# A change to a kernel

A Trainium2 kernel in Tile. Each change is traced through the code before it is run; then its result is given, and at the end why.

## The inputs

From the reference program:

~~~python
kernel_name = 'mk_recurrent_d1_jaxref_r2_9a3359'
_drawn_inputs = setup_inputs
def setup_inputs(seed: int=0):
    np.random.seed(seed)
    _w = jnp.asarray
    def _L0_attn_setup():
        import jax, jax.numpy as jnp
        import numpy as np
        D_MODEL = 512
        N_HEADS = 16
        D_K = D_MODEL // N_HEADS
        WINDOW = 256
        NEG_INF = -1e+30
        key = jax.random.key(seed)
        ks = jax.random.split(key, 9)
        d = D_MODEL
        scale = 0.02
        return {'x': jax.random.normal(ks[0], (1, 1024, d), dtype=jnp.float32), 'Wq': jax.random.normal(ks[1], (d, d), dtype=jnp.float32) * scale, 'bq': jax.random.normal(ks[2], (d,), dtype=jnp.float32) * scale, 'Wk': jax.random.normal(ks[3], (d, d), dtype=jnp.float32) * scale, 'bk': jax.random.normal(ks[4], (d,), dtype=jnp.float32) * scale, 'Wv': jax.random.normal(ks[5], (d, d), dtype=jnp.float32) * scale, 'bv': jax.random.normal(ks[6], (d,), dtype=jnp.float32) * scale, 'Wo': jax.random.normal(ks[7], (d, d), dtype=jnp.float32) * scale, 'bo': jax.random.normal(ks[8], (d,), dtype=jnp.float32) * scale}
    _L0_attn_in = _L0_attn_setup()
    def _L0_ffn_setup():
        import jax, jax.numpy as jnp
        import numpy as np
        MAX_VAL = 100.0
        key = jax.random.key(seed)
        k1, k2, k3 = jax.random.split(key, 3)
        B, S, D_IN, D_OUT = (4, 4096, 512, 512)
        x = jax.random.normal(k1, (B, S, D_IN), dtype=jnp.float32)
        weights = jax.random.normal(k2, (D_OUT, D_IN), dtype=jnp.float32)
        scale = jnp.ones((D_OUT,), dtype=jnp.float32)
        bias = jax.random.normal(k3, (D_OUT,), dtype=jnp.float32)
        return {'x': x, 'weights': weights, 'scale': scale, 'bias': bias}
    _L0_ffn_in = _L0_ffn_setup()
    _d = {'L0_attn_x': _L0_attn_in['x'], 'L0_attn_Wq': _L0_attn_in['Wq'], 'L0_attn_bq': _L0_attn_in['bq'], 'L0_attn_Wk': _L0_attn_in['Wk'], 'L0_attn_bk': _L0_attn_in['bk'], 'L0_attn_Wv': _L0_attn_in['Wv'], 'L0_attn_bv': _L0_attn_in['bv'], 'L0_attn_Wo': _L0_attn_in['Wo'], 'L0_attn_bo': _L0_attn_in['bo'], 'L0_ffn_weights': _L0_ffn_in['weights'], 'L0_ffn_scale': _L0_ffn_in['scale'], 'L0_ffn_bias': _L0_ffn_in['bias']}
    _x0 = _d['L0_attn_x']
    _d['L0_attn_x'] = jax.random.normal(jax.random.fold_in(jax.random.key(seed), 1), (8, 1024, 512), dtype=_x0.dtype)
    del _x0
    return _d
def setup_inputs(seed=0):
    import zlib
    import numpy as np
    out = dict(_drawn_inputs(seed))
    spreads = {'L0_ffn_scale': (1.0, 0.2)}
    factors = {'L0_attn_bq': 22.212, 'L0_attn_bk': 64.0, 'L0_ffn_bias': 3.253}
    for name, (base, spread) in spreads.items():
        noise = np.random.default_rng([zlib.crc32(name.encode()), seed]).standard_normal(out[name].shape)
        drawn = base * np.exp(spread * noise) if base else spread * noise
        out[name] = jnp.asarray(drawn.astype(out[name].dtype))
    for name, factor in factors.items():
        out[name] = (out[name] * factor).astype(out[name].dtype)
    return out
~~~

## The kernel

This version passes the check below.

~~~python
import math
from contextlib import ExitStack
import concourse.bass as bass
import concourse.tile as tile
from concourse import mybir
from concourse.masks import make_identity
from concourse._compat import with_exitstack
F32 = mybir.dt.float32
F32R = mybir.dt.float32r
BF16 = mybir.dt.bfloat16
AF = mybir.ActivationFunctionType
ALU = mybir.AluOpType
AX = mybir.AxisListType
P = 128
B = 8
L = 1024
D = 512
H = 16
DK = D // H
WINDOW = 256
NT = L // P
NC = D // P
NH = P // DK
HALF = 512
EPS = 1e-5
MAX_VAL = 100.0
MASKED = -1e30
LOWEST = -3.0e38
SCALE = 1.0 / math.sqrt(DK)
NW = L // WINDOW
MT = P // NW
assert MT == 32 and DK == 32 and NW == 4
S_QUADS = [
    [(4, 0, 512)],
    [(5, 0, 512)],
    [(6, 0, 512)],
    [(7, 0, 512)],
    [(7, 512, 1024)],
    [(4, 512, 640), (6, 512, 896)],
    [(5, 512, 768), (1, 0, 256)],
    [(3, 0, 512)],
    [(0, 0, 128), (2, 0, 384)],
]
T_QUADS = [
    [(1, 0, 0)],
    [(1, 1, 0)],
    [(1, 2, 0)],
    [(1, 3, 0)],
    [(1, 4, 0)],
    [(1, 5, 128), (1, 7, 384)],
    [(1, 6, 256), (0, 2, 256)],
    [(0, 0, 0)],
    [(0, 1, 128), (0, 3, 384)],
]
NQ = len(T_QUADS)
assert NQ == len(S_QUADS)
FIRST = {1: 0, 0: 6}
LAST = {1: 6, 0: 8}
TOTAL = {1: 0, 0: 7}
@with_exitstack
def tile_gated_window_attention(
    ctx: ExitStack,
    tc: tile.TileContext,
    x: bass.AP,
    wq: bass.AP,
    bq: bass.AP,
    wk: bass.AP,
    bk: bass.AP,
    wv: bass.AP,
    bv: bass.AP,
    wo: bass.AP,
    bo: bass.AP,
    fw: bass.AP,
    fscale: bass.AP,
    fbias: bass.AP,
    out: bass.AP,
):
    nc = tc.nc
    PSUM = bass.MemoryType.PSUM
    def pool(name, bufs, **kw):
        return ctx.enter_context(tc.tile_pool(name=name, bufs=bufs, **kw))
    const = pool("const", 1)
    xpool = pool("xpool", 5)
    xres = pool("xres", 3)
    seq = pool("seq", 2)
    vpool = pool("vpool", 12)
    qk = pool("qk", 3)
    heads = pool("heads", 6)
    probs = pool("probs", 2)
    total = pool("total", 1)
    tmp = pool("tmp", 5)
    parts = pool("parts", 1)
    rows_p = pool("rows", 1)
    small = pool("small", 4)
    spill = pool("spill", 2, space=bass.MemoryType.DRAM)
    ps_q = pool("ps_q", 1, space=PSUM)
    ps_a = pool("ps_a", 2, space=PSUM)
    ps_t = pool("ps_t", 2, space=PSUM)
    ctx.enter_context(tc.manual_schedule())
    def head_rows(h):
        return slice(h * DK, (h + 1) * DK)
    def bank(name, dtype=F32, n=512):
        return ps_t.tile([P, n], dtype, tag="bank", name=name)
    def temp(name):
        return tmp.tile([P, D], F32, tag="tmp", name=name)
    def tokens(a, b, it):
        return a[b].rearrange("(w m) d -> m w d", w=NW)[it * MT : (it + 1) * MT]
    xt = {}
    def load_x(b, it, queue=nc.sync):
        where, tag = (vpool, "v") if (b, it // 4) == (0, 1) else (xpool, "x")
        t = where.tile([P, D], F32, tag=tag, name=f"x_{b}_{it}")
        queue.dma_start(t, tokens(x, b, it))
        xt[b, it] = t
    staged = {}
    def fetch_weight(name, src, tiles, queues):
        staged[name] = [t[:, o, :] for t in tiles for o in range(t.shape[1])]
        n = D // len(tiles)
        for i, t in enumerate(tiles):
            queues[i % len(queues)].dma_start(t, src[i * n : (i + 1) * n, :].rearrange("(o p) d -> p o d", p=P))
    def chunks(where, tag, name):
        t = where.tile([P, NC, D], F32, tag=tag, name=name)
        return [t[:, 0:2, :], t[:, 2:4, :]]
    for it in range(4):
        load_x(0, it, (nc.sync, nc.scalar)[it % 2])
        if it == 1:
            fetch_weight("wk", wk, chunks(probs, "p", "wk_st"), [nc.sync, nc.scalar])
    bias_r = temp("bias_r")[0 : 3 * NC, 0:P]
    for i, src in enumerate((bq, bk, bv)):
        nc.sync.dma_start(bias_r[i * NC : (i + 1) * NC, :], src.rearrange("(c p) -> c p", p=P))
    bias_c = const.tile([P, 3 * NC], F32, name="bias_c")
    bq_c, bk_c, bv_c = (bias_c[:, i * NC : (i + 1) * NC] for i in range(3))
    for it in range(4, NT):
        load_x(0, it)
    fetch_weight("wq", wq, chunks(probs, "p", "wq_st"), [nc.sync])
    fetch_weight("wv", wv, chunks(total, "total1", "wv_st"), [nc.sync])
    fetch_weight("fw", fw, chunks(total, "total0", "fw_st"), [nc.sync])
    rows = {}
    for name, src in (("fscale", fscale), ("fbias", fbias), ("bo", bo)):
        t = const.tile([P, D], F32, name=f"{name}_r")
        nc.sync.dma_start(t, src.partition_broadcast(P))
        rows[name] = t
    fetch_weight(
        "wo", wo,
        [heads.tile([P, 1, D], F32, tag="a0", name=f"wo_st_{o}") for o in range(NC)], [nc.sync],
    )
    ident = const.tile([P, P], F32, name="ident")
    make_identity(nc, ident)
    identb = const.tile([P, P], BF16, name="identb")
    neg_half = const.tile([P, 4], F32, name="neg_half")
    nc.gpsimd.memset(neg_half, -0.5)
    ones = const.tile([P, DK], F32, name="ones")
    nc.gpsimd.memset(ones, 1.0)
    neg1 = const.tile([P, P], BF16, name="neg1")
    nc.gpsimd.memset(neg1, -1.0)
    after = const.tile([P, P], BF16, name="after")
    place_of = const.tile([P, P], BF16, name="place_of")
    stage = temp("stage")[:, 0:P]
    nc.gpsimd.memset(after, 0.0)
    nc.gpsimd.memset(stage, 0.0)
    for h in range(NH):
        own = after[h * MT : (h + 1) * MT, :].rearrange("r (m w) -> r m w", w=NW)
        nc.gpsimd.affine_select(
            out=own, in_=own, compare_op=ALU.is_ge, fill=MASKED, base=0,
            pattern=[[-1, MT], [0, NW]], channel_multiplier=1,
        )
    def more_constants():
        nc.vector.tensor_copy(identb, ident)
        for h in range(NH):
            own = slice(h * MT, (h + 1) * MT)
            nc.vector.tensor_copy(
                stage[own, :].rearrange("r (m w) -> r m w", w=NW),
                ident[own, own].unsqueeze(2).to_broadcast([MT, MT, NW]),
            )
        nc.vector.tensor_copy(place_of, stage)
    class Work:
        def __init__(
            self, cost, run, split=None, edge=False, late=False, ready=None, turn=False,
            opens=False, closes=False, slow=False,
        ):
            self.cost, self.run, self.split = cost, run, split
            self.edge, self.late, self.turn = edge or turn, late, turn
            self.opens, self.closes, self.slow = opens, closes, closes and slow
            self.ready = ready or (lambda: True)
            self.early = False
    wT, turned = {}, set()
    copies = [0]
    def evacuate(dst, src):
        copies[0] += 1
        if copies[0] % 2:
            nc.vector.tensor_copy(dst, src)
        else:
            nc.scalar.copy(dst, src)
    def turn_weight(name):
        def turn(c):
            if c == 0:
                wT[name] = const.tile(
                    [P, NC, D], F32R if name == "fw" else F32, name=f"{name}T"
                )
            dst = wT[name]
            if name == "wk":
                if c == 0:
                    staged["quad"] = ps_q.tile([P, NH, 512], F32, tag="quad", name="wkT")
                ps = staged["quad"][:, c, :]
            else:
                ps = bank(f"{name}T_{c}")
            for o in range(NC):
                nc.tensor.transpose(
                    ps[:, o * P : (o + 1) * P], staged[name][o][:, c * P : (c + 1) * P], ident
                )
            if name == "fw":
                sg = temp(f"sign_{c}")
                nc.vector.tensor_scalar(sg, ps, 0.0, 2.0, ALU.is_ge, ALU.mult)
                nc.vector.tensor_scalar(dst[:, c, :], sg, -1.0, None, ALU.add)
            elif name == "wo":
                nc.scalar.mul(dst[:, c, :], ps, 0.5)
                turned.add(("wo", c))
            elif name == "wk":
                staged["copy", c] = lambda: (
                    nc.vector.tensor_copy(dst[:, c, :], ps) if c % 2
                    else nc.scalar.copy(dst[:, c, :], ps)
                )
            else:
                evacuate(dst[:, c, :], ps)
        return [lambda c=c: turn(c) for c in range(NC)]
    xnT, scaled, normed = {}, set(), set()
    def norm_work(b, half):
        its = range(4 * half, 4 * half + 4)
        mv, rstd, shift_by = {}, {}, {}
        def stats(i, it):
            if i == 0:
                mv[0] = small.tile([P, 4, 2], F32, tag="mv", name=f"mv_{b}_{half}")
            st = small.tile([P, 6], F32, tag="st", name=f"st_{b}_{it}")
            nc.vector.bn_stats(st, xt[b, it])
            nc.vector.bn_aggr(mv[0][:, i, :], st)
        def scale(lo=0, hi=4):
            if lo == 0:
                rstd[0] = small.tile([P, 4], F32, tag="rstd", name=f"rstd_{b}_{half}")
            r = rstd[0][:, lo:hi]
            nc.gpsimd.tensor_scalar(r, mv[0][:, lo:hi, 1], EPS, None, ALU.add)
            nc.gpsimd.tensor_tensor(r, r, neg_half[:, lo:hi], ALU.pow)
            if b == 0:
                return
            shift_by[0] = small.tile([P, 4], F32, tag="nmr", name=f"nmr_{b}_{half}")
            scaled.add((b, half))
            nc.gpsimd.tensor_tensor(shift_by[0], mv[0][:, :, 0], rstd[0], ALU.mult)
            nc.gpsimd.tensor_scalar(shift_by[0], shift_by[0], -1.0, None, ALU.mult)
        def normalise(i, it):
            x = xt[b, it]
            normed.add((b, it))
            if b == 0:
                nc.vector.tensor_scalar(
                    x, x, mv[0][:, i, 0:1], rstd[0][:, i : i + 1], ALU.subtract, ALU.mult
                )
                return
            nc.scalar.activation(
                x, x, AF.Identity, bias=shift_by[0][:, i : i + 1], scale=rstd[0][:, i : i + 1]
            )
        def turn(i, it):
            if (b, half) not in xnT:
                xnT[b, half] = seq.tile([P, NC, HALF], F32, tag="xnT", name=f"xnT_{b}_{half}")
            turned.add((b, it))
            ps = bank(f"xnT_ps_{b}_{it}")
            x = xt.pop((b, it))
            normed.discard((b, it))
            for c in range(NC):
                nc.tensor.transpose(ps[:, c * P : (c + 1) * P], x[:, c * P : (c + 1) * P], ident)
            nc.scalar.copy(
                xnT[b, half][:, :, i * P : (i + 1) * P], ps.rearrange("p (c t) -> p c t", c=NC)
            )
        return (
            [lambda i=i, it=it: stats(i, it) for i, it in enumerate(its)],
            scale,
            [lambda i=i, it=it: normalise(i, it) for i, it in enumerate(its)],
            [lambda i=i, it=it: turn(i, it) for i, it in enumerate(its)],
        )
    def xn_cols(b, it):
        return xnT[b, it // 4][:, :, (it % 4) * P : (it % 4 + 1) * P]
    vt, qt, kt, gd = {}, {}, {}, {}
    def product(name, pairs, cost, after, ready=None, slow=False):
        hold = []
        n = len(pairs)
        def chunk(i, lo=0, hi=512):
            if i == 0 and lo == 0:
                hold.append(bank(name))
            lhsT, rhs = pairs[i]()
            for q in range(NH):
                cols = head_rows(q)
                nc.tensor.matmul(
                    hold[0][cols, lo:hi], lhsT=lhsT[:, cols], rhs=rhs[:, lo:hi],
                    start=(i == 0 and lo == 0), stop=(i == n - 1), skip_group_check=True,
                )
            if i == n - 1 and hi == 512:
                after(hold[0])
        def work(i):
            def piece(lo, hi, split=None):
                return Work(
                    (hi - lo) / 512 * cost, lambda: chunk(i, lo, hi), split, ready=ready,
                    opens=i == 0 and lo == 0, closes=i == n - 1 and hi == 512, slow=slow,
                )
            def split(part):
                at = min(max(64 * math.ceil(part / cost * 8 - 0.3), 192), 320)
                return [piece(0, at), piece(at, 512)]
            return piece(0, 512, split)
        return [work(i) for i in range(n)]
    def values_work(b, it):
        def after(ps):
            vt[b, it] = vpool.tile([P, D], F32, tag="v", name=f"v_{b}_{it}")
            nc.scalar.copy(vt[b, it], ps)
        return product(
            f"v_ps_{b}_{it}",
            [(lambda c=c: (xn_cols(b, it)[:, c, :], wT["wv"][:, c, :])) for c in range(NC)],
            0.86,
            after,
            lambda: (b, it) in turned,
        )
    def heads_work(b, g, half, which):
        w, bias, into = {"q": ("wq", bq_c, qt), "k": ("wk", bk_c, kt)}[which]
        def after(ps):
            if (b, g) not in into:
                into[b, g] = qk.tile([P, L], F32, tag=which, name=f"{which}_{b}_{g}")
            nc.scalar.activation(
                into[b, g][:, half * HALF : (half + 1) * HALF], ps, AF.Identity,
                bias=bias[:, g : g + 1], scale=1.0,
            )
        return product(
            f"{which}_ps_{b}_{g}_{half}",
            [
                (lambda c=c: (wT[w][:, c, g * P : (g + 1) * P], xnT[b, half][:, c, :]))
                for c in range(NC)
            ],
            0.86,
            after,
            lambda: all((b, half * 4 + i) in turned for i in range(4)),
        )
    def gate_work(b, it, plain=False):
        part, y, t = {}, {}, {}
        def split():
            src = xn_cols(b, it)
            for i in range(2):
                part[i] = parts.tile([P, NC, P], F32R, tag=f"x{i}", name=f"x{i}_{b}_{it}", bufs=2)
            nc.scalar.copy(part[0], src)
            nc.gpsimd.tensor_tensor(part[1], src, part[0].bitcast(F32), ALU.subtract)
        def after(ps):
            y[0] = temp(f"y_{b}_{it}")
            nc.vector.tensor_tensor(ps, ps, rows["fscale"], ALU.mult)
            nc.vector.tensor_tensor(y[0], ps, rows["fbias"], ALU.add)
            nc.gpsimd.tensor_scalar(y[0], y[0], MAX_VAL, -MAX_VAL, ALU.min, ALU.max)
        def squash():
            t[0] = temp(f"t_{b}_{it}")
            nc.scalar.activation(t[0], y[0], AF.Tanh, scale=0.5)
        def finish():
            nc.vector.scalar_tensor_tensor(t[0], t[0], 1.0, y[0], ALU.add, ALU.mult)
            if b not in gd:
                gd[b] = spill.tile([NT, P, D], F32, tag="g", name=f"g_{b}")
            nc.sync.dma_start(gd[b][it], t[0])
        squash = Work(0, squash, ready=lambda: 0 in y)
        finish = Work(0, finish, ready=lambda: 0 in t)
        hold = []
        def passes(i):
            if i == 0:
                hold.append(bank(f"y_ps_{b}_{it}"))
            for c in range(NC):
                nc.tensor.matmul(
                    hold[0], lhsT=part[i][:, c, :], rhs=wT["fw"][:, c, :],
                    start=(i == 0 and c == 0), stop=(i == 1 and c == NC - 1),
                )
            if i:
                after(hold[0])
        def both():
            passes(0)
            passes(1)
        if plain:
            main = product(
                f"y_ps_{b}_{it}",
                [(lambda c=c: (xn_cols(b, it)[:, c, :], wT["fw"].bitcast(F32)[:, c, :]))
                 for c in range(NC)],
                0.86,
                after,
                slow=True,
            )
            return None, main, squash, finish
        halves = [
            Work(1.0, lambda: passes(0), edge=True, ready=lambda: bool(part), opens=True),
            Work(1.0, lambda: passes(1), ready=lambda: bool(hold), closes=True, slow=True),
        ]
        main = Work(
            2.0, both, lambda _: halves, edge=True, ready=lambda: bool(part),
            opens=True, closes=True, slow=True,
        )
        split = Work(0, split, ready=lambda: (b, it) in turned)
        return split, [main], squash, finish
    mt = const.tile([P, NT, P], BF16, name="mt")
    nc.gpsimd.memset(mt, 0.0)
    pm = const.tile([P, 2, NT, NH], F32, name="pm")
    nc.gpsimd.memset(pm, LOWEST)
    shift = {}
    def quad(name):
        return ps_q.tile([P, NH, 512], F32, tag="quad", name=name)
    def maxima_quad(b, g, n):
        sc = quad(f"s_{b}_{g}_{n}")
        at, masked = 0, []
        for i, lo, hi in S_QUADS[n]:
            at += hi - lo
            if lo <= i * P < hi:
                masked.append(at // P - 1)
        if masked:
            step = max(masked[-1] - masked[0], 1)
            for h in range(NH):
                rows_h = after[head_rows(h), :].unsqueeze(1)
                nc.tensor.matmul(
                    sc[:, h, :].rearrange("p (a t) -> p a t", t=P)[:, masked[0] :: step, :],
                    lhsT=place_of[head_rows(h), :],
                    rhs=rows_h.to_broadcast([MT, len(masked), P]),
                    start=True,
                    stop=False,
                    skip_group_check=True,
                )
        at = 0
        for i, lo, hi in S_QUADS[n]:
            w = hi - lo
            for h in range(NH):
                nc.tensor.matmul(
                    sc[:, h, at : at + w],
                    lhsT=qt[b, g][head_rows(h), i * P : (i + 1) * P],
                    rhs=kt[b, g][head_rows(h), lo:hi],
                    start=(at == 0 and not masked),
                    stop=True,
                    skip_group_check=True,
                )
            at += w
        at = 0
        for i, lo, hi in S_QUADS[n]:
            w = hi - lo
            nc.vector.tensor_reduce(
                pm[:, 0 if lo == 0 else 1, i, :], sc[:, :, at : at + w], AX.X, ALU.max
            )
            at += w
    def shift_parts(half):
        its = slice(half * 4, half * 4 + 4)
        m = small.tile([P, 4, NH, 4], F32, tag="m", name="m", bufs=2)
        part = mt.rearrange("p i (h r) -> p i h r", h=NH)[:, its]
        both = pm.rearrange("p c i h -> p i h c")[:, its]
        def reduce(out, of, op=ALU.add, **kw):
            with nc.allow_low_precision(reason="parts of a maximum, together exact"):
                nc.vector.tensor_reduce(out, of, AX.X, op, **kw)
        reduce(m[:, :, :, 0], both, ALU.max)
        reduce(part[:, :, :, 0], both, ALU.max)
        reduce(m[:, :, :, 1], part[:, :, :, 0:1], negate=True)
        reduce(m[:, :, :, 2], m[:, :, :, 0:2])
        reduce(part[:, :, :, 1], m[:, :, :, 0:2])
        reduce(m[:, :, :, 3], part[:, :, :, 1:2], negate=True)
        reduce(part[:, :, :, 2], m[:, :, :, 2:4])
    def shift_rows(b, g, half):
        ps = bank(f"mT_ps_{b}_{g}_{half}")
        for i in range(4):
            for h in range(NH):
                nc.tensor.matmul(
                    ps[head_rows(h), i * P : (i + 1) * P],
                    lhsT=mt[:, half * 4 + i, head_rows(h)], rhs=identb,
                    start=(i == 0), stop=True, skip_group_check=True,
                )
        t = rows_p.tile([P, HALF], BF16, tag=f"shift{half}", name=f"shift_{b}_{g}_{half}")
        nc.scalar.copy(t, ps)
        shift[b, g, half] = t
    def segments(n):
        at, segs = 0, []
        for f, j, lo in T_QUADS[n]:
            segs.append((f, j, lo, HALF - lo, at))
            at += HALF - lo
        return segs, at
    pts = {}
    def probs_quad(b, g, n):
        segs, width = segments(n)
        sc = quad(f"t_{b}_{g}_{n}")
        for k, (f, j, lo, w, at) in enumerate(segs):
            for h in range(NH):
                r = slice(h * DK, h * DK + 3)
                nc.tensor.matmul(
                    sc[:, h, at : at + w],
                    lhsT=neg1[r, :],
                    rhs=shift[b, g, f][r, lo : lo + w],
                    start=(k == 0),
                    stop=False,
                    skip_group_check=True,
                )
        for f, j, lo, w, at in segs:
            if j * P >= f * HALF:
                for h in range(NH):
                    nc.tensor.matmul(
                        sc[:, h, at : at + P],
                        lhsT=after[head_rows(h), :],
                        rhs=place_of[head_rows(h), :],
                        start=False,
                        stop=False,
                        skip_group_check=True,
                    )
        for f, j, lo, w, at in segs:
            q0 = f * HALF + lo
            for h in range(NH):
                nc.tensor.matmul(
                    sc[:, h, at : at + w],
                    lhsT=kt[b, g][head_rows(h), j * P : (j + 1) * P],
                    rhs=qt[b, g][head_rows(h), q0 : q0 + w],
                    start=False,
                    stop=True,
                    skip_group_check=True,
                )
        into = [f for f in (0, 1) if TOTAL[f] == n]
        if into:
            pt = total.tile([P, NH, HALF], F32, tag=f"total{into[0]}", name=f"p_{b}_{g}_{n}")
        else:
            pt = probs.tile([P, NH, HALF], F32, tag="p", name=f"p_{b}_{g}_{n}")
        nc.scalar.activation(pt[:, :, :width], sc[:, :, :width], AF.Exp, scale=SCALE)
        pts[b, g, n] = pt
    av = {}
    aT = {}
    def attend_quad(b, g, n):
        segs, _ = segments(n)
        for k, (f, j, lo, w, at) in enumerate(segs):
            first = n == FIRST[f]
            if first:
                av[b, g, f] = ps_a.tile([P, HALF], F32, tag="av", name=f"av_{b}_{g}_{f}")
            for h in range(NH):
                nc.tensor.matmul(
                    av[b, g, f][head_rows(h), lo : lo + w],
                    lhsT=vt[b, j][:, g * P + h * DK : g * P + (h + 1) * DK],
                    rhs=pts[b, g, n][:, h, at : at + w],
                    start=first,
                    stop=(n == LAST[f] and all(s[0] != f for s in segs[k + 1 :])),
                    skip_group_check=True,
                )
    def add_probs(b, g, n, held=False):
        def add(f, m, lo, w, at):
            t, p = pts[b, g, TOTAL[f]], pts[b, g, m]
            n_at_once = max(HALF // w, 1)
            for h in range(0, NH, n_at_once):
                hs = slice(h, h + n_at_once)
                nc.gpsimd.tensor_tensor(
                    t[:, hs, lo : lo + w], t[:, hs, lo : lo + w], p[:, hs, at : at + w], ALU.add
                )
        for f, j, lo, w, at in segments(n)[0]:
            if n > TOTAL[f] and not held:
                add(f, n, lo, w, at)
        for f in (0, 1):
            if n == TOTAL[f] and held:
                for early in range(FIRST[f], n):
                    for f2, j, lo, w, at in segments(early)[0]:
                        if f2 == f:
                            add(f, early, lo, w, at)
    def keep_sum(b, g, f, ps):
        aT[b, g, f] = heads.tile([P, HALF], F32, tag=f"a{f}", name=f"aT_{b}_{g}_{f}")
        nc.scalar.copy(aT[b, g, f], ps)
    def sum_keys(b, g, f):
        ps = bank(f"sum_{b}_{g}_{f}")
        for h in range(NH):
            nc.tensor.matmul(
                ps[head_rows(h), :],
                lhsT=ones,
                rhs=pts[b, g, TOTAL[f]][:, h, :],
                start=True,
                stop=True,
                skip_group_check=True,
            )
        keep_sum(b, g, f, ps)
    sums = {}
    def sum_quad(b, g, n):
        segs, _ = segments(n)
        for k, (f, j, lo, w, at) in enumerate(segs):
            first = n == FIRST[f]
            last = n == LAST[f] and all(s[0] != f for s in segs[k + 1 :])
            if first:
                sums[f] = bank(f"sum_{b}_{g}_{f}")
            for h in range(NH):
                nc.tensor.matmul(
                    sums[f][head_rows(h), lo : lo + w],
                    lhsT=ones,
                    rhs=pts[b, g, n][:, h, at : at + w],
                    start=first,
                    stop=last,
                    skip_group_check=True,
                )
            if last:
                keep_sum(b, g, f, sums[f])
    def invert(b, g, f, part):
        r = aT[b, g, f][:, part * P : (part + 1) * P]
        nc.vector.reciprocal(r, r)
    def normalise_heads(b, g, f, part=None):
        cols = slice(0, HALF) if part is None else slice(part * P, (part + 1) * P)
        nc.vector.tensor_tensor(
            aT[b, g, f][:, cols], av[b, g, f][:, cols], aT[b, g, f][:, cols], ALU.mult
        )
    back = {}
    def output_work(b, it):
        def fetch():
            g = xres.tile([P, D], F32, tag="io", name=f"gb_{b}_{it}")
            nc.sync.dma_start(g, gd[b][it])
            where, tag = (xres, "io") if b + 1 < B else (xpool, "x")
            xr = where.tile([P, D], F32, tag=tag, name=f"xb_{b}_{it}")
            nc.sync.dma_start(xr, tokens(x, b, it))
            back[it] = g, xr
        def after(ps):
            gb, xr = back.pop(it)
            s = temp(f"s_{b}_{it}")
            nc.vector.tensor_tensor(ps, ps, rows["bo"], ALU.add)
            nc.vector.tensor_tensor(s, ps, gb, ALU.mult)
            nc.gpsimd.tensor_tensor(s, s, xr, ALU.add)
            nc.sync.dma_start(tokens(out, b, it), s)
        pairs = [
            (lambda g=g: (aT[b, g, it // 4][:, (it % 4) * P : (it % 4 + 1) * P], wT["wo"][:, g, :]))
            for g in range(NC)
        ]
        return fetch, product(f"o_ps_{b}_{it}", pairs, 0.86, after, lambda: it in back, True)
    def last_output(b, it):
        gb, xr = back.pop(it)
        s = temp(f"s_{b}_{it}")
        def ahead():
            nc.gpsimd.tensor_tensor(s, gb, rows["bo"], ALU.mult)
            nc.gpsimd.tensor_tensor(xr, xr, s, ALU.add)
        def rest():
            for part, queue in enumerate((nc.sync, nc.scalar)):
                at = slice(part * 256, part * 256 + 256)
                ps = bank(f"o_ps_{b}_{it}_{part}")
                for g in range(NC):
                    for h in range(NH):
                        cols = slice((it % 4) * P + h * DK, (it % 4) * P + (h + 1) * DK)
                        nc.tensor.matmul(
                            ps[head_rows(h), 0:256],
                            lhsT=aT[b, g, it // 4][:, cols],
                            rhs=wT["wo"][:, g, at],
                            start=(g == 0),
                            stop=(g == NC - 1),
                            skip_group_check=True,
                        )
                nc.vector.tensor_tensor(s[:, at], ps[:, 0:256], gb[:, at], ALU.mult)
                nc.vector.tensor_tensor(s[:, at], s[:, at], xr[:, at], ALU.add)
                queue.dma_start(tokens(out, b, it)[:, :, at], s[:, at])
        return ahead, rest
    def row_work():
        wide = []
        def spread():
            wide.append(temp("bvb").rearrange("p (c t) -> p c t", c=NC))
            nc.vector.tensor_copy(wide[0], bv_c.unsqueeze(2).to_broadcast([P, NC, P]))
        def after(ps):
            nc.vector.scalar_tensor_tensor(rows["bo"], rows["bo"], 0.5, ps, ALU.mult, ALU.add)
        return spread, product(
            "bo_ps", [(lambda c=c: (wide[0][:, c, :], wT["wo"][:, c, :])) for c in range(NC)], 0.86, after,
            lambda: bool(wide) and all(("wo", c) in turned for c in range(NC)), True,
        )
    STEADY = (
        "V4 G2 V5 q20 | V7 G3 V6 k20 q21 G4 k21",
        "O4 G5 O5 | q30 N0 k30 O6 q31 G6 k31 G7",
        "N1 O7 O0 | O1 k00' V0' q00' O2 O3 q01'",
        "k01' V1' | q11' G0' V2' k10' G1' V3' k11' q10'",
    )
    OPENING = (
        "V2 G0 V3 V4 G1 V5 V7 V6 G2 k20 q21 k21",
        "G3 q20 q30 N0 k30 | G4 q31 G5 k31 G6 V0'",
        "G7 N1 W0 V1' W1 | k00' W2 q00' W3 V2' V3' q01'",
        "k01' G0' | q11' k10' R G1' k11' q10'",
    )
    CLOSING = (
        "V4 V5 | q20 V7 V6 k20 q21 k21",
        "O4 O5 | q30 k30 O6 q31 O7 k31",
        "H2 O0 H3 O1 H4 O2 H5 O3 H6 H7 |",
        "-",
    )
    class Block:
        def __init__(self, at, main):
            self.at, self.main, self.head, self.tail = at, main, [], []
            self.early = False
        def work(self):
            def free(fns):
                return [fn if isinstance(fn, Work) else Work(0, fn) for fn in fns]
            works = free(self.head) + self.main + free(self.tail)
            for w in works:
                w.early = self.early
            return works
    blocks, links = [], []
    def link(i, fn, tail=False):
        links.append((i, fn, tail))
    def plan(b, g, text):
        for word in text.split():
            kind, number = word[0], word.strip("'")[1:]
            bb = b + word.count("'")
            i = len(blocks)
            if kind == "|":
                for block in blocks:
                    block.early = block.early or block.at == (b, g)
                continue
            if kind == "N":
                half = int(number)
                stats, scale, normalise, turn = norm_work(b + 1, half)
                for k in range(4):
                    done = lambda key=(b + 1, 4 * half + k): key in normed
                    there = lambda key=(b + 1, 4 * half + k): key in xt
                    link(
                        i - 5 + (2 + k // 2 if half else 0) + k // 2,
                        Work(0, stats[k], late=True, ready=there),
                    )
                    by = lambda key=(b + 1, half): key in scaled
                    link(i + half + max(1, k), Work(0, normalise[k], ready=by))
                    link(i + half + 2 + k, Work(0.5, turn[k], turn=True, ready=done))
                link(i - 2 + 2 * half, Work(0, scale, late=True, ready=there))
                continue
            if kind == "-":
                main = []
            elif kind in "qk":
                main = heads_work(bb, int(number[0]), int(number[1]), kind)
            elif kind == "V":
                main = values_work(bb, int(number))
            elif kind == "W":
                main = [Work(0.5, turn_weight("wo")[int(number)], turn=True)]
            elif kind == "R":
                spread, main = row_work()
                link(i - 3, spread)
            elif kind == "O":
                fetch, main = output_work(b - 1, int(number))
                link(i - 1, fetch)
            else:
                split, main, squash, finish = gate_work(bb, int(number), kind == "H")
                if split is not None:
                    link(i - 3, split)
                later = 1 if b in (0, B - 1) else 0
                link(i + 2 + later, squash)
                link(i + 3 + later, finish)
            blocks.append(Block((b, g), main))
    for b in range(B):
        for g in range(NC):
            n0 = len(blocks)
            plan(b, g, (OPENING if b == 0 else STEADY if b + 1 < B else CLOSING)[g])
            if b + 1 == B:
                continue
            if g == 0:
                for it in range(4):
                    link(n0 + 1 + it, lambda b=b, it=it: load_x(b + 1, it))
            elif g == 1:
                for k in range(4):
                    ready = lambda key=(b + 1, k - 1): key[1] < 0 or key in turned
                    fn = lambda b=b, it=4 + k: load_x(b + 1, it)
                    link(n0 + 5 + k, Work(0, fn, ready=ready), True)
    for i, fn, tail in links:
        block = blocks[min(max(i, 0), len(blocks) - 1)]
        if isinstance(fn, Work) and fn.cost:
            block.main.insert(len(block.main) - 1, fn)
        elif tail or i >= len(blocks):
            block.tail.append(fn)
        else:
            block.head.append(fn)
    def beside(b, g):
        return [work for block in blocks if block.at == (b, g) for work in block.work()]
    class Beside:
        def __init__(self, work, own):
            self.work = list(work)
            self.own = list(own)
        def share(self):
            even = (sum(w.cost for w in self.work) + sum(self.own)) / len(self.own)
            return even - self.own.pop(0)
        def closes_slowly(self, want):
            for w in self.work:
                want -= w.cost
                if w.slow or want < 0:
                    return w.slow and want > -0.1
            return False
        def turn_ahead(self):
            i = next((i for i, w in enumerate(self.work) if w.turn), None)
            if i is None or not self.work[i].ready():
                return 0
            cost = 0.0
            for w in self.work:
                cost += 0 if w.turn else w.cost
                if cost > 2.4:
                    return 0
                if w.cost and not w.ready():
                    w = self.work.pop(i)
                    w.run()
                    return w.cost
            return 0
        def fill(self, want, kept=None, early=False, turns=1):
            spent, edge, put_off = 0.0, [], []
            since, slow, next_open = 9.0, False, False
            while self.work:
                w = self.work[0]
                if early and not w.early:
                    break
                free = w.cost == 0
                if not (free or w.turn or w.ready()):
                    while edge:
                        edge.pop(0).run()
                if not w.ready() or w.turn and turns < 1:
                    if not (free or w.turn):
                        break
                    turns = 0 if w.turn else turns
                    put_off.append(self.work.pop(0))
                    continue
                if w.late:
                    behind.append(w)
                elif free and kept is not None:
                    kept.append(w)
                elif free or spent + w.cost <= want + 0.1:
                    if w.edge:
                        edge.append(w)
                    else:
                        w.run()
                elif spent > want - (0.3 if w.cost == 1 else 0.1):
                    break
                elif w.split:
                    self.work[0:1] = w.split(want - spent)
                    for part in self.work[:2]:
                        part.early = w.early
                    continue
                elif w.edge:
                    edge.append(w)
                else:
                    w.run()
                if w.opens:
                    next_open = since < 9
                since += w.cost
                if w.closes:
                    since, slow, next_open = 0.0, w.slow, False
                turns -= w.turn
                spent += w.cost
                self.work.pop(0)
            again = []
            for w in edge:
                if w.turn and next_open and (slow or since < 0.8):
                    again.append(w)
                else:
                    w.run()
            self.work[0:0] = again + put_off
            if again:
                spent -= sum(w.cost for w in again)
                spent += self.fill(want - spent, kept, early, 0)
            return spent
    behind = []
    sides = {}
    def side(b, g):
        if (b, g) not in sides:
            old = (b, g) != (0, 0)
            own = [0.35, 0, 0.86 * old, 0, 0, 0, 0, 0.35, 0.86]
            sides[b, g] = Beside(beside(b, g), own)
        return sides[b, g]
    norms = [norm_work(0, half) for half in range(2)]
    warm = ps_a.tile([P, 512], F32, tag="av", name="warm")
    def idle_turns(n):
        for _ in range(n):
            nc.tensor.transpose(warm[:, 0:P], ident, ident)
    idle_turns(36)
    stats, scale, normalise, turn = norms[0]
    key_turns, first_keys = turn_weight("wk"), heads_work(0, 0, 0, "k")
    first_keys = [w.split(0.43) for w in first_keys]
    stats[0]()
    stats[1]()
    scale(0, 2)
    for k in range(2):
        normalise[k]()
    for k in range(2):
        turn[k]()
    idle_turns(4)
    for c in range(NC):
        key_turns[c]()
    staged["copy", 0]()
    stats[2]()
    staged["copy", 2]()
    staged["copy", 1]()
    staged["copy", 3]()
    stats[3]()
    scale(2, 4)
    for k in range(2, 4):
        normalise[k]()
    for low, _ in first_keys:
        low.run()
    ps = ps_a.tile([P, 512], F32, tag="av", name="bias_ps")
    nc.tensor.transpose(ps[:, 0 : 3 * NC], bias_r, ident[0 : 3 * NC, 0 : 3 * NC])
    nc.scalar.copy(bias_c, ps[:, 0 : 3 * NC])
    idle_turns(6)
    for k in range(2, 4):
        turn[k]()
        idle_turns(4)
    for _, high in first_keys:
        high.run()
    more_constants()
    stats, scale = norms[1][:2]
    for k in range(0, 4, 2):
        stats[k]()
        stats[k + 1]()
        scale(k, k + 2)
    for fn in turn_weight("wq"):
        fn()
    for w in heads_work(0, 0, 0, "q"):
        w.run()
    for k in range(4):
        norms[1][2][k]()
        norms[1][3][k]()
    for w in heads_work(0, 0, 1, "q"):
        w.run()
    def woven(works, turns):
        turns = [Work(0.5, fn) for fn in turns]
        return works[:2] + turns[:1] + works[2:] + turns[1:]
    wv_turns, fw_turns = turn_weight("wv"), turn_weight("fw")
    start = heads_work(0, 0, 1, "k")
    start += woven(heads_work(0, 1, 1, "q"), wv_turns[:2])
    start += woven(heads_work(0, 1, 0, "k"), wv_turns[2:])
    start += values_work(0, 0)
    start += woven(heads_work(0, 1, 1, "k"), fw_turns[:2])
    start += woven(heads_work(0, 1, 0, "q"), fw_turns[2:])
    start += values_work(0, 1)
    start = Beside(start, [0] * NQ)
    for n in range(NQ):
        maxima_quad(0, 0, n)
        if n == 6:
            shift_parts(1)
        if n == NQ - 1:
            shift_parts(0)
        start.fill(start.share())
        if n == 7:
            shift_rows(0, 0, 1)
    start.fill(1e9)
    steps = [(b, g, n) for b in range(B) for g in range(NC) for n in range(NQ)]
    for s, (b, g, n) in enumerate(steps):
        last = (b, g) == (B - 1, NC - 1)
        nxt = None if last else (b, g + 1) if g + 1 < NC else (b + 1, 0)
        old = None if (b, g) == (0, 0) else (b, g - 1) if g else (b - 1, NC - 1)
        turn = {0: (b, g, 0), 7: (*nxt, 1) if nxt else None}.get(n)
        add = {LAST[1] + 2: None if last else (b, g, 1), 2: (*old, 0) if old else None}.get(n)
        now, kept = side(b, g), []
        mine = now.own[0]
        share = now.share()
        line = [now, side(*nxt)] if nxt else [now]
        def fill(want, kept=None, turns=1):
            spent = 0.0
            for one in line:
                if spent < want - 0.1:
                    spent += one.fill(want - spent, kept, one is not now, turns)
                if any(w.cost and not w.turn for w in one.work):
                    break
            return spent
        probs_quad(b, g, n)
        if s:
            attend_quad(*steps[s - 1])
            if last and n:
                sum_quad(*steps[s - 1])
            else:
                add_probs(*steps[s - 1], held=True)
        if add:
            sum_keys(*add)
            invert(*add, 0)
        if n == 0 and old is not None:
            invert(*old, 1, 2)
            invert(*old, 1, 3)
        first = nxt is not None and turn and now.closes_slowly(1.2 - mine)
        if first:
            shift_rows(*turn)
        want = max(1.2 + 0.86 * (s == 0) - mine, 0.0) if nxt else share
        spent = fill(want, kept, 0)
        if nxt and spent < want - 0.5:
            spent += fill(want - spent, kept)
        share -= spent
        if turn and not first:
            shift_rows(*turn)
        if nxt is not None:
            maxima_quad(*nxt, n)
            if n == 6:
                shift_parts(1)
            if n == 8:
                shift_parts(0)
        if not last:
            add_probs(b, g, n)
        if add:
            invert(*add, 1)
        if old is not None:
            if n == 0:
                normalise_heads(*old, 1)
            if n == 3:
                invert(*old, 0, 2)
                invert(*old, 0, 3)
            if n == 4:
                normalise_heads(*old, 0)
        if last and n == LAST[1] + 1:
            for part in range(4):
                invert(b, g, 1, part)
            normalise_heads(b, g, 1)
        for w in kept:
            w.run()
        spent = now.fill(1e9) if n == NQ - 1 else 0.0
        if nxt:
            want = max(share, 2.45 if len(S_QUADS[n]) > 1 else 2.35) - spent
            turned_now = now.turn_ahead()
            want -= turned_now
            want -= fill(want, turns=0 if turned_now else 1)
            if want > 0.5:
                want -= fill(want, turns=2)
        if n == NQ - 1:
            if nxt:
                for w in now.work:
                    w.early = True
                side(*nxt).work[0:0] = now.work
            continue
        for w in behind[:2]:
            w.run()
        del behind[:2]
    b, g = B - 1, NC - 1
    attend_quad(b, g, NQ - 1)
    sum_quad(b, g, NQ - 1)
    units = {it: output_work(b, it) for it in range(NT)}
    order = (4, 5, 6, 7, 0, 1, 2, 3)
    for it in order[:2]:
        units[it][0]()
    for i, it in enumerate(order):
        if i + 2 < NT:
            units[order[i + 2]][0]()
        if i + 1 < NT and order[i + 1] < 4:
            invert(b, g, 0, order[i + 1])
            normalise_heads(b, g, 0, order[i + 1])
        if it == order[-1]:
            rest()
            continue
        if it == order[-2]:
            ahead, rest = last_output(b, order[-1])
            ahead()
        for w in units[it][1]:
            w.run()
_INS = [
    "L0_attn_x",
    "L0_attn_Wq",
    "L0_attn_bq",
    "L0_attn_Wk",
    "L0_attn_bk",
    "L0_attn_Wv",
    "L0_attn_bv",
    "L0_attn_Wo",
    "L0_attn_bo",
    "L0_ffn_weights",
    "L0_ffn_scale",
    "L0_ffn_bias",
]
_OUTS = [((B, L, D), "float32")]
def kernel(**inputs):
    import numpy as _np
    import concourse.bacc as _bacc
    import concourse.tile as _tile
    from concourse import mybir as _mybir
    from concourse.bass_utils import run_bass_kernel_spmd as _run
    nc = _bacc.Bacc("TRN2", target_bir_lowering=False, num_devices=1)
    arrays, args = {}, []
    for name in _INS:
        a = _np.ascontiguousarray(inputs[name])
        arrays[f"in_{name}_dram"] = a
        args.append(
            nc.dram_tensor(
                f"in_{name}_dram", a.shape, _mybir.dt.from_np(a.dtype), kind="ExternalInput"
            ).ap()
        )
    for i, (shape, dtype) in enumerate(_OUTS):
        dt = _mybir.dt.from_np(_np.dtype(dtype))
        args.append(nc.dram_tensor(f"out_{i}_dram", shape, dt, kind="ExternalOutput").ap())
    with _tile.TileContext(nc) as tc:
        tile_gated_window_attention(tc, *args)
    r = _run(nc, [arrays], core_ids=[0])
    got = tuple(r.results[0][f"out_{i}_dram"] for i in range(len(_OUTS)))
    return got[0]
~~~

## The check

Each version is built for the chip and then run in the instruction-level simulator with its race detector on. The run must end, and the outputs must be finite and agree with the reference within bounds. A version can fail by a data race, a semaphore race, a deadlock, NaN or inf, wrong values, a read of memory that it has not written, or a refusal by the build. The simulator fills memory that was never written with NaN and refuses most reads of bytes that still belong to an earlier tile. Tile gives a tile its slot at its first write; tiles of one tag take their slots in the order in which the code first writes them, while other ready work may be reordered; a deadlock over slots is found when the kernel is built.

## Change 1, to the kernel above

~~~diff
--- before.py
+++ after.py
@@ -631,8 +631,8 @@
                             stop=(g == NC - 1),
                             skip_group_check=True,
                         )
-                nc.vector.tensor_tensor(s[:, at], ps[:, 0:256], gb[:, at], ALU.mult)
-                nc.vector.tensor_tensor(s[:, at], s[:, at], xr[:, at], ALU.add)
+                nc.vector.tensor_tensor(ps[:, 0:256], ps[:, 0:256], gb[:, at], ALU.mult)
+                nc.vector.tensor_tensor(s[:, at], ps[:, 0:256], xr[:, at], ALU.add)
                 queue.dma_start(tokens(out, b, it)[:, :, at], s[:, at])
         return ahead, rest
     def row_work():
@@ -658,11 +658,12 @@
         "G7 N1 W0 V1' W1 | k00' W2 q00' W3 V2' V3' q01'",
         "k01' G0' | q11' k10' R G1' k11' q10'",
     )
+    BEFORE_LAST = STEADY[:3] + ("k01' V1' | q11' G0' V2' k10' V3' k11' q10'",)
     CLOSING = (
         "V4 V5 | q20 V7 V6 k20 q21 k21",
         "O4 O5 | q30 k30 O6 q31 O7 k31",
-        "H2 O0 H3 O1 H4 O2 H5 O3 H6 H7 |",
-        "-",
+        "H2 O0 H3 O1 H4 O2 H5 O3 H6 H7",
+        "H1",
     )
     class Block:
         def __init__(self, at, main):
@@ -702,9 +703,7 @@
                     link(i + half + 2 + k, Work(0.5, turn[k], turn=True, ready=done))
                 link(i - 2 + 2 * half, Work(0, scale, late=True, ready=there))
                 continue
-            if kind == "-":
-                main = []
-            elif kind in "qk":
+            if kind in "qk":
                 main = heads_work(bb, int(number[0]), int(number[1]), kind)
             elif kind == "V":
                 main = values_work(bb, int(number))
@@ -724,10 +723,11 @@
                 link(i + 2 + later, squash)
                 link(i + 3 + later, finish)
             blocks.append(Block((b, g), main))
+    PLANS = [OPENING] + [STEADY] * (B - 3) + [BEFORE_LAST, CLOSING]
     for b in range(B):
         for g in range(NC):
             n0 = len(blocks)
-            plan(b, g, (OPENING if b == 0 else STEADY if b + 1 < B else CLOSING)[g])
+            plan(b, g, PLANS[b][g])
             if b + 1 == B:
                 continue
             if g == 0:
@@ -950,6 +950,8 @@
         first = nxt is not None and turn and now.closes_slowly(1.2 - mine)
         if first:
             shift_rows(*turn)
+        if not nxt:
+            share = 1.72 if n < 2 else 0.0
         want = max(1.2 + 0.86 * (s == 0) - mine, 0.0) if nxt else share
         spent = fill(want, kept, 0)
         if nxt and spent < want - 0.5:
~~~

### Trace

1. The diff in order.
 - `last_output.rest`: the product now goes in place into the PSUM tile `ps[:, 0:256]`, and the sum goes from `ps` into `s`.
 - `BEFORE_LAST`: STEADY without `G1'` in its fourth string.
 - `CLOSING`: the `|` is gone from the third string, and the fourth is `H1` instead of `-`.
 - `plan`: the `-` branch is removed.
 - `PLANS`: picks the strings per b.
 - Step loop: for the last (b, g), `share = 1.72 if n < 2 else 0.0`.
 - Touched through these: tags "bank" (2), "tmp" (5), "xnT" (2), "g" (2).

2. `rest`: is the in-place PSUM write legal? `ps` is F32, VectorE has one PSUM input (`ps`) while `gb` is in SBUF, and the output is 4-byte. The Trainium skill allows VectorE 4-byte writes to PSUM and one tensor input from there. The value is still ps*gb + xr. `s` was scratch in `ahead`, where `xr` has absorbed it; Tile tracks its overwrite. Closed by `nc.vector.tensor_tensor(s[:, at], ps[:, 0:256], xr[:, at], ALU.add)`, which follows on the same tile dependency.

3. `PLANS` has 1 + 5 + 2 = 8 entries. Gates of b=7: `G0'` from b=6, then H2..H7 and H1, all eight. For b=6, `G0'` and `G1'` still come from b=5. `-` no longer occurs. `gd[7]` is created by the finish of `G0'`, still in (6,3).

4. Does H1 still find its operands? `xnT[7,0]` and `xnT[7,1]` are the last two tiles of a two-slot tag, so nothing replaces them. `wT["fw"]` is const. The plain product already serves H2..H7, so the arithmetic is of the same kind.

5. Dropping `|`: blocks of (7,2) are no longer `early`, so (7,1) cannot run them. They all run in (7,2) at the latest by `now.fill(1e9)` at n=8. Tag a0 has six slots: (6,0..3), (7,0), (7,1); the seventh, `aT[7,2,0]`, comes at n=2 of (7,3), after O0..O3. Enough.

6. Where do the links of H5, H6, H7 and H1 land? Relative indices: H5=6, O3=7, H6=8, H7=9, H1=10, length 11, `later` = 1.
 - H5: squash at 9, finish at 10, the head of H1's block.
 - H6: squash at 11, finish at 12, clamped to the tail of block 10.
 - H7 and H1: also in that tail.
 So (7,3) work is: fin5, four H1 chunks of 0.86, sq6, fin6, sq7, fin7, sq1, fin1.

7. Bank tag at (7,3). n=0: H1 opens a bank with two chunks, then `shift_rows(7,3,0)` takes the other and an ACT copy frees it. n=1: `sum_quad` opens `sums[1]`, while H1's bank closes in the same step's fill. n=2: `sum_keys` takes the bank that H1 freed. Slots come from a free pool, so two suffice.

8. Tmp tag at (7,3), `tmp = pool("tmp", 5)`. At entry y5, t5, y6, y7 are live: H6 and H7 ran in (7,2), but their squashes sit in the new tail.
 - n=0: want 1.72. fin5 is free and ready, so it goes to `kept`. Chunks 0 and 1 run, spent 1.72. Chunk 2 would give 2.58 > 1.82, and 1.72 > 1.62, so break. The tail is not reached. fin5 then runs and y5, t5 become free.
 - n=1: chunks 2 and 3 run; `after` writes y1. Live: y6, y7, y1. The loop continues over the free items: sq6 goes to `kept`; fin6 has `ready=lambda: 0 in t`, false since sq6 has not run, so it goes to `put_off`; likewise sq7 kept, fin7 put off, sq1 kept, fin1 put off.
 - `for w in kept: w.run()` runs sq6, sq7, sq1 in succession: t6, t7, t1. Tiles wanted: y6, y7, y1, t6, t7, t1 = six, for five slots.

9. Which instruction frees a slot for t1? y6 and t6 are last read by fin6: `nc.vector.scalar_tensor_tensor(t[0], t[0], 1.0, y[0], ...)` and the DMA of t6. When is fin6 emitted? At n=2..7 `share` is 0, so `if spent < want - 0.1` reads 0 < -0.1, false, and `one.fill` is not called at all. It is emitted only at n=8 by `now.fill(1e9)`.

10. Could DVE reach fin6 while ACT waits at sq1? ACT holds sq1's activation, whose first write needs the slot. Behind it on ACT stand the Exp of n=2 and `keep_sum`'s `nc.scalar.copy` for (7,2,0). On DVE, `invert(*add, 0)` at n=2 reads that copy's output and stands before fin6. So: sq1 waits for fin6, fin6 is behind the reciprocal on DVE, the reciprocal waits for `keep_sum`, and `keep_sum` is behind sq1 on ACT. The Trainium skill gives both ScalarE and VectorE strict FIFO queues. That is a cycle in the written order.

11. Did the earlier arrangement have the same count? There the tail had no H1: at n=1 kept was fin5, sq6, sq7, with fin5 first, so y6, y7, t6, t7 made four. The extra pair y1, t1 is what exceeds five.

12. Can something undo the cycle? `tc.manual_schedule()` is entered, and its effect is not printed. If the builder hoisted fin6, which depends only on sq6, ahead of the stalled work, the slot would be freed and the rest would run. In written order nothing frees it. This is the one uncertainty.

13. Weighing: values, operands, banks and DRAM tiles hold. The one fault found is six "tmp" tiles wanted at once at n=1 of (7,3), with all their releases deferred to n=8 behind work that depends on the stalled ACT queue. The forecast is a slot deadlock, probably reported while the kernel is built.

Verdict before the run: it deadlocks (chance of passing: 20 in 100).

### Result

The version deadlocked.

~~~text
DeadlockException: Deadlock detected!
Tile t_7_1_21648 (needed by I-21649, InstActivation from kernel.py::350) is waiting for a slot of tag 'tmp' of pool 'tmp' (bufs=5); all of that tag's slots are held by t_7_6_21644, t_7_7_21646, y_7_1_21640, y_7_6_21458, y_7_7_21555.
Tile t_7_3_3_21678 (needed by I-21679, InstMatmult from kernel.py::478) is waiting for a slot of tag 'quad' of pool 'ps_q' (bufs=1); all of that tag's slots are held by t_7_3_2_21650.
If the tiles on a line above must be live at the same time, raise bufs= for their tag or give some of them another tag.
  line 1058, in kernel: with _tile.TileContext(nc) as tc:
~~~

## Trying a fix

Steps 8 to 10 already found this fault: `t_7_1` is the sixth "tmp" tile, and the five holders named are `t_7_6`, `t_7_7`, `y_7_1`, `y_7_6`, `y_7_7`. The second line follows from it: `t_7_3_3` waits for `t_7_3_2`, whose Exp stands behind the stalled Tanh on ScalarE.

~~~diff
--- before.py
+++ after.py
@@ -954,5 +954,5 @@
             share = 1.72 if n < 2 else 0.0
         want = max(1.2 + 0.86 * (s == 0) - mine, 0.0) if nxt else share
-        spent = fill(want, kept, 0)
+        spent = fill(want, kept if nxt else None, 0)
         if nxt and spent < want - 0.5:
             spent += fill(want - spent, kept)
~~~

With no `kept` list in (7,3), each squash runs inside `fill`, so its finish is ready next and is written before the following squash. At n=1 y6, y7, y1 and t6 make four tiles, and `fin6`, which frees two, is written before t7. Banks are unchanged: H1 still closes before `sum_keys` at n=2. The remaining risk is a fault further on, in the altered last outputs, that the deadlock hid; their in-place PSUM arithmetic looks sound. Chance of passing: 90 in 100.

The patched version passed the check.

The pass confirms that writing each finish before the next squash in (7,3) breaks the cycle. It does not prove the forecast's four-tile count, which the code gives, and the patched version was not run on a chip. The patch cures the fault and keeps every line of the change. It gives up the placing of (7,3)'s free items behind the other work of their step.

## Why change 1 failed

Work written in a fixed order may need a slot only if what releases it can complete without the work that waits; the trace reads this from the in-order queues and the deferred finishes, and the build confirms it.

Before the change the tail held two squashes, so four "tmp" tiles sufficed. With no `share` override, n=3 got 1.21/6, about 0.20, so `one.fill` was called and the finishes were emitted there.

On a chip. The build stops while the instructions are being ordered, so no program exists and nothing reaches a chip.

The trace in hindsight. No correction to the deciding steps 8 to 10 is needed: they name the holders and the waiting tile, and the sum of 0.86 twice, 1.72, recounts.

Step 12 left open whether the builder would hoist fin6 under `tc.manual_schedule()`, whose effect is not printed; the result settles that it did not. Step 11's count of four for the starting kernel holds too.

The "quad" line of the message was not foretold by name, but follows from step 10's Exp of n=2 standing behind sq1. That the patched version passes with only the emission order of (7,3)'s free items altered agrees with step 9: the late release was at fault, not the five slots alone.

To carry over. When work that allocates tiles moves to the end of a hand-ordered schedule, or its fill budget goes to zero, count the live tiles of each tag at every step from the move on. Where more are wanted than there are slots, find the step that emits each release, and check that neither what the release needs nor what stands before it in its queue depends on the instruction waiting for the slot.
